# A change to a kernel

A Trainium2 kernel in raw Bass. Each change is traced through the code before it is run; then its result is given, and at the end why.

## The inputs

From the reference program:

~~~python
kernel_name = 'mk_conv_preact_d2_conv_nchw128_4916a9'
~~~

The reference program's inputs, by name, type and shape:

~~~text
x: float32 [8, 128, 256, 256]
L0_conv_w_c1: float32 [128, 512]
L0_conv_b_c1: float32 [128]
L0_conv_bn1_g: float32 [128]
L0_conv_bn1_b: float32 [128]
L0_conv_dw_w: float32 [128, 1, 3, 3]
L0_conv_dw_b: float32 [128]
L0_conv_gn_g: float32 [128]
L0_conv_gn_b: float32 [128]
L0_conv_pw1_w: float32 [128, 128]
L0_conv_pw1_b: float32 [128]
L0_conv_pw2_w: float32 [128, 128]
L0_conv_pw2_b: float32 [128]
L0_conv_w_c2: float32 [512, 128]
L0_conv_b_c2: float32 [512]
L0_conv_bn2_g: float32 [512]
L0_conv_bn2_b: float32 [512]
L1_conv_kernel: float32 [4, 4]
~~~

## The kernel

This version passes the check below. Parts that the changes do not touch are left out, as marked.

~~~python
import numpy as np
import concourse.bass as bass
from concourse import mybir
from contextlib import ExitStack
F32 = mybir.dt.float32
F32R = mybir.dt.float32r
BF16 = mybir.dt.bfloat16
ALU = mybir.AluOpType
ACT = mybir.ActivationFunctionType
AX = mybir.AxisListType
B, C, H, W = 8, 128, 256, 256
HW = H * W
H2, W2 = H // 2, W // 2
HW2 = H2 * W2
GRP = 4
NG = C // GRP
EPS = 1e-5
BANK = 512
TAPS = 9
BN_W = 6
V_BC1, V_BN1G, V_BN1B, V_DWB, V_GNG, V_GNB, V_PW1B, V_PW2B = range(8)
V_BC2, V_BN2G, V_BN2B, V_DWW = 8, 12, 16, 20
V_ALL = V_DWW + TAPS
K_ID = 0
K_G4 = K_ID + C
K_GM = K_G4 + C
K_TM = K_GM + NG
K_HM = K_TM + 4 * 128
K_H1 = K_HM + 2 * 4 * 128
K_ALL = K_H1 + W
HALO_ROWS = 3
Q_STEP = 32
HALO_P = 2 * Q_STEP + 4 * HALO_ROWS
# ... lines 34 to 54 left out
    def __init__(self, engine, semaphore, base=0):
        self.engine, self.semaphore, self.base, self.n = engine, semaphore, base, 0
    def link(self, instruction):
        self.n += 1
        instruction.then_inc(self.semaphore, 1)
        self.engine.wait_ge(self.semaphore, self.base + self.n)
def build(nc, x, vec, wc1, pw1, pw2, wc2, kern, halo_k, const, out):
    z_d = nc.dram_tensor("z_scratch", (C, B, HW2), F32, kind="Internal").ap()
    u_d = nc.dram_tensor("u_scratch", (C, B, HW2), F32, kind="Internal").ap()
    y_d = nc.dram_tensor("y_scratch", (B, C, H, W), F32, kind="Internal").ap()
    with ExitStack() as keep:
        def sbk(name, shape, dt=F32):
            return keep.enter_context(nc.sbuf_tensor(name, shape, dt))
        K = sbk("constants", [128, K_ALL])
        V = sbk("vectors", [128, V_ALL])
        KR = sbk("blur_taps", [128, 16])
        HK = sbk("blur_halo_taps", [128, 4])
# ... lines 72 to 85 left out
        sem = lambda name: keep.enter_context(nc.semaphore(name))
# ... lines 87 to 93 left out
ROWS1 = 16
CH1 = H // ROWS1
NS = 11
AGAIN = 6
LOADS = CH1 + AGAIN
LINKS1 = 5
def conv_position(load):
    return load - AGAIN
def phase_conv1(nc, kp, x, vec, wc1, kern, halo_k, const, z_d):
    K, V, n128 = kp["K"], kp["V"], kp["n128"]
    CW = ROWS1 * W
    ZW = CW // 4
    with ExitStack() as ctx:
        sb = lambda name, shape, dt=F32: ctx.enter_context(nc.sbuf_tensor(name, shape, dt))
        ps = lambda name, shape: ctx.enter_context(nc.psum_tensor(name, shape, F32))
        sem = kp["sem"]
        ring = sb("x_ring", [128, NS, CW])
        stats = sb("x_stats", [128, CH1 * CW // BANK, BN_W])
        w_ph = sb("w_phase", [128, 4, C])
        w_f = sb("w_folded", [128, 4, C])
# ... lines 114 to 139 left out
        s_evac = sem("z_evacuated")
        s_sq = sem("z_squared")
        s_zst = [sem(f"z_stored{i}") for i in range(2)]
        xv = x.rearrange("b c h w -> b c (h w)")
        block = ctx.enter_context(nc.Block())
        def chunk_of(load):
            return load if load < CH1 else load - CH1
        @block.sync
        def _(sp):
            n = 0
            for dst, src in ((K[:], const), (V[:], vec), (w_sub, wc1), (kp["KR"][:], kern),
                             (kp["HK"][:], halo_k)):
                sp.dma_start(dst, src).then_inc(s_const, 16)
            with sp.Fori(0, B) as b:
                for load in range(LOADS):
                    before = load - NS
                    if 0 <= before < AGAIN:
                        sp.wait_ge(s_stat, b * CH1 + before + 1)
                    elif before >= 0:
                        sp.wait_ge(s_conv, b * CH1 + CH1 + conv_position(before) + 1)
                    else:
                        sp.wait_ge(s_conv, b * CH1 + conv_position(load + NS) + 1)
                    c0 = chunk_of(load) * CW
                    sp.dma_start(ring[:, load % NS, :],
                                 xv[bass.ds(b, 1), :, c0:c0 + CW].rearrange("b c n -> c (b n)")
                                 ).then_inc(s_x[load % NS], 16)
        @block.gpsimd
        def _(pool):
            pool.memset(kp["neg_half"][:], -0.5).then_inc(s_set, 1)
            pool.memset(n128[:], 1.0 / C).then_inc(s_set, 1)
            pool.memset(kp["quarter"][:], 1.0 / GRP).then_inc(s_set, 1)
            pool.wait_ge(s_set, 3)
            with pool.Fori(0, B) as b:
                pool.wait_ge(s_ve, b + 1)
                nc.gpsimd.tensor_tensor(rs[:], ve[:], kp["neg_half"][:, 0:1], ALU.pow).then_inc(s_rs, 1)
        @block.vector
        def _(dve):
            dve.wait_ge(s_const, 16 * 5)
            pair = w_sub.rearrange("p (a b) o -> p a b o", b=2)
            nc.vector.tensor_tensor(t_ab[:, 0:2, :], pair[:, :, 0, :], pair[:, :, 1, :], ALU.add).then_inc(s_prep, 1)
            nc.vector.tensor_tensor(t_ab[:, 2:4, :], pair[:, :, 0, :], pair[:, :, 1, :], ALU.subtract).then_inc(s_prep, 1)
            dve.wait_ge(s_prep, 2)
            tp = t_ab.rearrange("p (a b) o -> p a b o", b=2)
            wp = w_ph[:].rearrange("p (a b) o -> p a b o", b=2)
            nc.vector.tensor_tensor(wp[:, :, 0, :], tp[:, :, 0, :], tp[:, :, 1, :], ALU.add).then_inc(s_prep, 1)
            nc.vector.tensor_tensor(wp[:, :, 1, :], tp[:, :, 0, :], tp[:, :, 1, :], ALU.subtract).then_inc(s_prep, 1)
            dve.wait_ge(s_prep, 4)
            nc.vector.tensor_scalar(w_ph[:], w_ph[:], 0.5, None, ALU.mult).then_inc(s_prep, 1)
            dve.wait_ge(s_prep, 5)
            with dve.Fori(0, B) as b:
                for c in range(CH1):
                    dve.wait_ge(s_x[c % NS], b * 32 + 16 * (c // NS + 1))
                    for k in range(CW // BANK):
                        ins = nc.vector.bn_stats(stats[:, c * (CW // BANK) + k, :],
                                                 ring[:, c % NS, k * BANK:(k + 1) * BANK])
                    ins.then_inc(s_stat, 1)
                dve.wait_ge(s_stat, b * CH1 + CH1)
                nc.vector.memset(waiter[:], 0.0)
                nc.vector.bn_aggr(mv[:], stats[:].rearrange("p a b -> p (a b)")).then_inc(s_mv, 1)
                dve.wait_ge(s_mv, b * 2 + 1)
                ch = Chain(dve, s_link, b * LINKS1)
                dve.wait_ge(s_avg, b * 2 + 1)
                ch.link(nc.vector.tensor_copy(kp["x_gmean"][:, bass.ds(b, 1)], small[:, 0:1]))
                ch.link(nc.vector.tensor_copy(kp["x_cmean"][:, bass.ds(b, 1)], mv[:, 0:1]))
                ch.link(nc.vector.tensor_tensor(d[:], mv[:, 0:1], small[:, 0:1], ALU.subtract))
                ch.link(nc.vector.scalar_tensor_tensor(d[:], d[:], d[:], mv[:, 1:2], ALU.mult, ALU.add))
                ch.link(nc.vector.tensor_copy(negb[:], small[:, 0:1]))
                nc.vector.tensor_copy(mv[:, 1:2], d[:]).then_inc(s_mv, 1)
                dve.wait_ge(s_avg, b * 2 + 2)
                nc.vector.tensor_scalar(ve[:], small[:, 1:2], EPS, None, ALU.add).then_inc(s_ve, 1)
                dve.wait_ge(s_rs, b + 1)
                nc.vector.tensor_scalar(w_f[:], w_ph[:], rs[:], None, ALU.mult).then_inc(s_fold, 1)
                dve.wait_ge(s_bmm, b + 1)
                dve.wait_ge(s_sq, b * CH1)
                nc.vector.tensor_scalar(bias[:], small[:, 2:3], -1.0, None, ALU.mult).then_inc(s_bias, 1)
                assert ch.n == LINKS1
        @block.tensor
        def _(pe):
            pe.sem_inc(s_conv, CH1)
            pe.wait_ge(s_const, 16 * 5)
            pe.wait_ge(s_set, 3)
            with pe.Fori(0, B) as b:
                pe.wait_ge(s_mv, b * 2 + 1)
                nc.tensor.matmul(small[:, 0:1], K[:, K_G4:K_G4 + C], mv[:, 0:1], start=True, stop=True).then_inc(s_avg, 1)
                pe.wait_ge(s_mv, b * 2 + 2)
                nc.tensor.matmul(small[:, 1:2], K[:, K_G4:K_G4 + C], mv[:, 1:2], start=True, stop=True).then_inc(s_avg, 1)
                pe.wait_ge(s_fold, b + 1)
                for p in range(4):
                    ins = nc.tensor.matmul(small[:, 2:3], w_f[:, p, :], negb[:], start=(p == 0), stop=(p == 3))
                ins.then_inc(s_bmm, 1)
                for q in range(CH1):
                    load = q + AGAIN
                    pe.wait_ge(s_x[load % NS], b * 32 + 16 * (load // NS + 1))
                    if q >= 3:
                        pe.wait_ge(s_sq, b * CH1 + q - 2)
                    else:
                        pe.wait_ge(s_sq, b * CH1)
                    px = ring[:, load % NS, :].rearrange("c (i a j e) -> c a e i j", a=2, e=2, j=W2)
                    for half in range(2):
                        rows = slice(half * 4, half * 4 + 4)
                        for p in range(4):
                            ins = nc.tensor.matmul(zp[q % 3][:, half * BANK:(half + 1) * BANK],
                                                   w_f[:, p, :], px[:, p // 2, p % 2, rows, :],
                                                   start=(p == 0), stop=(p == 3))
                    ins.then_inc(s_conv, 1)
        @block.scalar
        def _(act):
            zv = z_d.rearrange("c b n -> b c n")
            with act.Fori(0, B) as b:
                act.wait_ge(s_bias, b + 1)
                for q in range(CH1):
                    act.wait_ge(s_conv, b * CH1 + CH1 + q + 1)
                    act.wait_ge(s_zst[q % 2], b * 16 * (CH1 // 2) + 16 * (q // 2))
                    nc.scalar.activation(zt[:, q % 2, :], zp[q % 3][:], ACT.Identity, bias=bias[:],
                                         accum_out=kp["z_sum"][:, bass.ds(b * CH1 + q, 1)]).then_inc(s_evac, 1)
                    act.wait_ge(s_evac, b * CH1 + q + 1)
                    nc.scalar.activation(zp[q % 3][:], zp[q % 3][:], ACT.Square, bias=bias[:],
                                         accum_out=kp["z_sq"][:, bass.ds(b * CH1 + q, 1)]).then_inc(s_sq, 1)
                    chunk = chunk_of(q + AGAIN)
                    act.dma_start(zv[bass.ds(b, 1), :, chunk * ZW:(chunk + 1) * ZW].rearrange("b c n -> c (b n)"),
                                  zt[:, q % 2, :]).then_inc(s_zst[q % 2], 16)
            for i in range(2):
                act.wait_ge(s_zst[i], 16 * B * CH1 // 2)
R2 = BANK // W2
STEPS = H2 // R2
PE_TAPS = 5
LINKS_LN = 6
def phase_mix(nc, kp, pw1, pw2, z_d, u_d):
    K, V, n128, neg_half = kp["K"], kp["V"], kp["n128"], kp["neg_half"]
    gram = kp["gram"]
    DVE_TAPS = TAPS - PE_TAPS
    with ExitStack() as ctx:
        sb = lambda name, shape, dt=F32: ctx.enter_context(nc.sbuf_tensor(name, shape, dt))
        ps = lambda name, shape: ctx.enter_context(nc.psum_tensor(name, shape, F32))
        sem = kp["sem"]
        plane = sb("h_plane", [128, H2 + 2, W2 + 2])
        o_buf = sb("depthwise_out", [128, STEPS, BANK])
        z_in = sb("z_in", [128, 4, BANK])
        diag = sb("tap_diagonals", [128, PE_TAPS, C])
        w1 = sb("pw1_weights", [128, C])
        w1f = sb("pw1_folded", [128, C])
        w2 = sb("pw2_weights", [128, C])
# ... lines 282 to 299 left out
        s_lk = sem("vector_link2")
        s_lk_tap = sem("tap_link")
        s_lk_ln = sem("layer_norm_link")
        s_pow = sem("pow_wanted2")
# ... lines 304 to 316 left out
        s_p2 = sem("pw2_ready")
        s_u = sem("u_ready")
        s_tr = sem("u_transposed_psum")
        s_ut = sem("u_transposed_sbuf")
        s_gm = sem("gram_step_done")
        s_ust = [sem(f"u_stored{i}") for i in range(4)]
        zv = z_d.rearrange("c b n -> b c n")
        uv = u_d.rearrange("c b n -> b c n")
        block = ctx.enter_context(nc.Block())
        def tap(k, j):
            kh, kw = k // 3, k % 3
            return plane[:, j * R2 + kh:j * R2 + kh + R2, kw:kw + W2]
        def rows_of(j):
            return plane[:, 1 + j * R2:1 + (j + 1) * R2, 1:1 + W2]
        @block.sync
        def _(sp):
            sp.dma_start(w1[:], pw1).then_inc(s_w, 16)
            sp.dma_start(w2[:], pw2).then_inc(s_w, 16)
            with sp.Fori(0, B) as b:
                for j in range(STEPS):
                    sp.wait_ge(s_h, b * (STEPS + 1) + j + 1)
                    sp.dma_start(z_in[:, j % 4, :],
                                 zv[bass.ds(b, 1), :, j * BANK:(j + 1) * BANK].rearrange("b c n -> c (b n)")
                                 ).then_inc(s_z[j % 4], 16)
                for j in range(STEPS):
                    sp.wait_ge(s_u, b * STEPS + j + 1)
                    sp.dma_start(uv[bass.ds(b, 1), :, j * BANK:(j + 1) * BANK].rearrange("b c n -> c (b n)"),
                                 u_t[:, j % 4, :]).then_inc(s_ust[j % 4], 16)
            for i in range(4):
                sp.wait_ge(s_ust[i], 16 * B * STEPS // 4)
        @block.gpsimd
        def _(pool):
            pool.memset(plane[:].rearrange("p a b -> p (a b)"), 0.0).then_inc(s_zero, 1)
            pool.memset(u_tr[:, :, :, C:C + 1], 1.0).then_inc(s_zero, 1)
            pool.wait_ge(s_pow, 1)
            nc.gpsimd.tensor_tensor(t[:, 3:4], t[:, 2:3], neg_half[:, 0:1], ALU.pow).then_inc(s_rs, 1)
            with pool.Fori(0, B) as b:
                pool.wait_ge(s_pow, b + 2)
                nc.gpsimd.tensor_tensor(t[:, 3:4], t[:, 2:3], neg_half[:, 0:1], ALU.pow).then_inc(s_rs, 1)
        @block.vector
        def _(dve):
            N = float(B * HW2)
            lk = Chain(dve, s_lk)
            lk.link(nc.vector.memset(gram[:], 0.0))
            lk.link(nc.vector.reduce_sum(t[:, 0:1], kp["z_sum"][:], AX.X))
            lk.link(nc.vector.reduce_sum(t[:, 1:2], kp["z_sq"][:], AX.X))
            lk.link(nc.vector.tensor_scalar(t[:, 0:2], t[:, 0:2], 1.0 / N, None, ALU.mult))
            lk.link(nc.vector.tensor_tensor(t[:, 4:5], t[:, 0:1], t[:, 0:1], ALU.mult))
            lk.link(nc.vector.tensor_tensor(t[:, 4:5], t[:, 1:2], t[:, 4:5], ALU.subtract))
            nc.vector.tensor_scalar(t[:, 2:3], t[:, 4:5], EPS, None, ALU.add).then_inc(s_pow, 1)
            lk.link(nc.vector.tensor_tensor(t[:, 5:6], t[:, 0:1], V[:, V_BC1:V_BC1 + 1], ALU.add))
            lk.link(nc.vector.tensor_tensor(t[:, 6:7], V[:, V_BC1:V_BC1 + 1], t[:, 5:6], ALU.subtract))
            dve.wait_ge(s_rs, 1)
            lk.link(nc.vector.tensor_tensor(bn1_a[:], t[:, 3:4], V[:, V_BN1G:V_BN1G + 1], ALU.mult))
            nc.vector.scalar_tensor_tensor(bn1_d[:], t[:, 6:7], bn1_a[:], V[:, V_BN1B:V_BN1B + 1],
                                           ALU.mult, ALU.add).then_inc(s_bn1, 1)
            for k in range(PE_TAPS):
                nc.vector.tensor_scalar(diag[:, k, :], K[:, K_ID:K_ID + C], V[:, V_DWW + k:V_DWW + k + 1],
                                        None, ALU.mult).then_inc(s_bn1, 1)
            dve.wait_ge(s_w, 32)
            with dve.Fori(0, B) as b:
                taps = Chain(dve, s_lk_tap, b * STEPS * DVE_TAPS)
                for j in range(STEPS):
                    dve.wait_ge(s_dw, b * STEPS + j + 1)
                    for n, k in enumerate(range(PE_TAPS, TAPS)):
                        ins = nc.vector.scalar_tensor_tensor(
                            o_buf[:, j, :].rearrange("p (r c) -> p r c", c=W2), tap(k, j),
                            V[:, V_DWW + k:V_DWW + k + 1],
                            (dw_p[j % 2][:] if n == 0 else o_buf[:, j, :]).rearrange("p (r c) -> p r c", c=W2),
                            ALU.mult, ALU.add)
                        taps.link(ins)
                    nc.vector.bn_stats(bst[:, j, :], o_buf[:, j, :]).then_inc(s_o, 1)
                ln = Chain(dve, s_lk_ln, b * LINKS_LN)
                dve.wait_ge(s_o, (b + 1) * STEPS)
                nc.vector.memset(waiter[:], 0.0)
                ln.link(nc.vector.bn_aggr(mv[:], bst[:].rearrange("p a b -> p (a b)")))
                nc.vector.tensor_tensor(t[:, 0:1], mv[:, 0:1], V[:, V_DWB:V_DWB + 1], ALU.add).then_inc(s_lnm, 1)
                dve.wait_ge(s_lna, b * 2 + 1)
                dve.wait_ge(s_lnm, b * 2 + 1)
                ln.link(nc.vector.tensor_tensor(t[:, 4:5], t[:, 0:1], small[:, 0:1], ALU.subtract))
                ln.link(nc.vector.tensor_tensor(t[:, 5:6], V[:, V_DWB:V_DWB + 1], small[:, 0:1], ALU.subtract))
                nc.vector.scalar_tensor_tensor(t[:, 1:2], t[:, 4:5], t[:, 4:5], mv[:, 1:2],
                                               ALU.mult, ALU.add).then_inc(s_lnm, 1)
                dve.wait_ge(s_lna, b * 2 + 2)
                nc.vector.tensor_scalar(t[:, 2:3], small[:, 1:2], EPS, None, ALU.add).then_inc(s_pow, 1)
                dve.wait_ge(s_rs, b + 2)
                ln.link(nc.vector.tensor_tensor(t[:, 6:7], t[:, 3:4], V[:, V_GNG:V_GNG + 1], ALU.mult))
                ln.link(nc.vector.tensor_scalar(w1f[:], w1[:], t[:, 6:7], None, ALU.mult))
                nc.vector.scalar_tensor_tensor(t[:, 7:8], t[:, 5:6], t[:, 6:7], V[:, V_GNB:V_GNB + 1],
                                               ALU.mult, ALU.add).then_inc(s_ln, 1)
                dve.wait_ge(s_lnb, b + 1)
                nc.vector.tensor_tensor(b1[:], small[:, 2:3], V[:, V_PW1B:V_PW1B + 1], ALU.add).then_inc(s_b1, 1)
                for j in range(STEPS):
                    dve.wait_ge(s_p2, b * STEPS + j + 1)
                    dve.wait_ge(s_ust[j % 4], b * 16 * (STEPS // 4) + 16 * (j // 4))
                    if j >= 4:
                        dve.wait_ge(s_tr, b * STEPS + j - 3)
                    nc.vector.scalar_tensor_tensor(
                        u_t[:, j % 4, :].rearrange("p (r c) -> p r c", c=W2),
                        p2_p[:].rearrange("p (r c) -> p r c", c=W2), V[:, V_PW2B:V_PW2B + 1],
                        rows_of(j), ALU.add, ALU.add).then_inc(s_u, 1)
                dve.wait_ge(s_gm, (b + 1) * STEPS)
                ln.link(nc.vector.tensor_tensor(gram[:], gram[:], g_p[:, 0:C + 1], ALU.add))
                assert ln.n == LINKS_LN
        @block.tensor
        def _(pe):
            pe.wait_ge(s_bn1, 1 + PE_TAPS)
            pe.wait_ge(s_w, 32)
            pe.wait_ge(s_zero, 2)
            with pe.Fori(0, B) as b:
                for j in range(STEPS):
                    pe.wait_ge(s_h, 4 + b * (STEPS + 1) + j + 2)
                    if j >= 2:
                        pe.wait_ge(s_lk_tap, b * STEPS * DVE_TAPS + (j - 2) * DVE_TAPS + 1)
                    else:
                        pe.wait_ge(s_lk_tap, b * STEPS * DVE_TAPS)
                    for k in range(PE_TAPS):
                        ins = nc.tensor.matmul(dw_p[j % 2][:], diag[:, k, :], tap(k, j),
                                               start=(k == 0), stop=(k == PE_TAPS - 1))
                    ins.then_inc(s_dw, 1)
                pe.wait_ge(s_lnm, b * 2 + 1)
                nc.tensor.matmul(small[:, 0:1], n128[:], t[:, 0:1], start=True, stop=True).then_inc(s_lna, 1)
                pe.wait_ge(s_lnm, b * 2 + 2)
                nc.tensor.matmul(small[:, 1:2], n128[:], t[:, 1:2], start=True, stop=True).then_inc(s_lna, 1)
                pe.wait_ge(s_ln, b + 1)
                nc.tensor.matmul(small[:, 2:3], w1[:], t[:, 7:8], start=True, stop=True).then_inc(s_lnb, 1)
                def pw1_step(j):
                    if j >= 2:
                        pe.wait_ge(s_g1, b * STEPS + j - 1)
                    nc.tensor.matmul(p1_p[j % 2][:], w1f[:], o_buf[:, j, :], start=True, stop=True).then_inc(s_p1, 1)
                def pw2_step(j):
                    pe.wait_ge(s_g1, b * STEPS + j + 1)
                    pe.wait_ge(s_u, b * STEPS + j)
                    nc.tensor.matmul(p2_p[:], w2[:], v_t[:, j % 2, :], start=True, stop=True).then_inc(s_p2, 1)
                def transpose_step(j):
                    pe.wait_ge(s_u, b * STEPS + j + 1)
                    if j >= 2:
                        pe.wait_ge(s_ut, b * STEPS + j - 1)
                    for q in range(4):
                        ins = nc.tensor.transpose(tr_p[j % 2][:, q * C:(q + 1) * C],
                                                  u_t[:, j % 4, q * C:(q + 1) * C], K[:, K_ID:K_ID + C])
                    ins.then_inc(s_tr, 1)
                def gram_step(j):
                    pe.wait_ge(s_ut, b * STEPS + j + 1)
                    for q in range(4):
                        ins = nc.tensor.matmul(g_p[:, 0:C + 1], u_tr[:, j % 2, q, 0:C], u_tr[:, j % 2, q, :],
                                               start=(j == 0 and q == 0), stop=(j == STEPS - 1 and q == 3))
                    ins.then_inc(s_gm, 1)
                pw1_step(0)
                for j in range(STEPS + 2):
                    if j + 1 < STEPS:
                        pw1_step(j + 1)
                    if j < STEPS:
                        pw2_step(j)
                    if 1 <= j <= STEPS:
                        transpose_step(j - 1)
                    if j >= 2:
                        gram_step(j - 2)
        @block.scalar
        def _(act):
            act.sem_inc(s_h, 4)
            act.wait_ge(s_bn1, 1)
            act.wait_ge(s_zero, 2)
            with act.Fori(0, B) as b:
                act.wait_ge(s_u, b * STEPS)
                for j in range(STEPS):
                    act.wait_ge(s_z[j % 4], b * 16 * (STEPS // 4) + 16 * (j // 4 + 1))
                    nc.scalar.activation(rows_of(j), z_in[:, j % 4, :].rearrange("p (r c) -> p r c", c=W2),
                                         ACT.Gelu, scale=bn1_a[:], bias=bn1_d[:]).then_inc(s_h, 1)
                act.wait_ge(s_h, 4 + b * (STEPS + 1) + STEPS)
                act.sem_inc(s_h, 1)
                act.wait_ge(s_b1, b + 1)
                def evacuate(j):
                    act.wait_ge(s_tr, b * STEPS + j + 1)
                    if j >= 2:
                        act.wait_ge(s_gm, b * STEPS + j - 1)
                    nc.scalar.activation(u_tr[:, j % 2, :, 0:C], tr_p[j % 2][:].rearrange("p (q c) -> p q c", c=C),
                                         ACT.Copy).then_inc(s_ut, 1)
                for j in range(STEPS):
                    act.wait_ge(s_p1, b * STEPS + j + 1)
                    if j >= 2:
                        act.wait_ge(s_p2, b * STEPS + j - 1)
                    nc.scalar.activation(v_t[:, j % 2, :], p1_p[j % 2][:], ACT.Gelu, bias=b1[:]).then_inc(s_g1, 1)
                    if j >= 1:
                        evacuate(j - 1)
                evacuate(STEPS - 1)
ROWS3 = 16
UNITS3 = H // ROWS3
UW = ROWS3 * W // 4
def phase_conv2(nc, kp, wc2, x, u_d, y_d):
    K, V, neg_half, gram = kp["K"], kp["V"], kp["neg_half"], kp["gram"]
    bn2_a, bn2_d = kp["bn2_a"], kp["bn2_d"]
    with ExitStack() as ctx:
        sb = lambda name, shape, dt=F32: ctx.enter_context(nc.sbuf_tensor(name, shape, dt))
        ps = lambda name, shape: ctx.enter_context(nc.psum_tensor(name, shape, F32))
# ... lines 512 to 530 left out
        s_rs = sem("rstd_ready3")
        s_bn2 = sem("bn2_ready")
        s_x = [sem(f"x_in{i}") for i in range(4)]
        s_u = [sem(f"u_in_loaded{i}") for i in range(4)]
        s_mm = sem("conv2_half_done")
        s_ge = sem("gelu2_half_done")
        s_bf = sem("pair_sums_done")
        s_half = sem("residual_added")
        s_y = sem("y_ready")
        s_sq = sem("y_squared")
        s_yst = [sem(f"y_stored{i}") for i in range(4)]
        uv = u_d.rearrange("c b n -> b c n")
        xv = x.rearrange("b c h w -> b c (h w)")
        yv = y_d.rearrange("b c h w -> b c (h w)")
        XW = ROWS3 * W
        block = ctx.enter_context(nc.Block())
        @block.sync
        def _(sp):
            sp.dma_start(w[:], wc2).then_inc(s_w, 16)
            with sp.Fori(0, B) as b:
                for k in range(UNITS3):
                    i = k % 4
                    sp.wait_ge(s_mm, b * 2 * UNITS3 + 2 * k + 2)
                    sp.dma_start(u_t[:, i, :], uv[bass.ds(b, 1), :, k * UW:(k + 1) * UW].rearrange("b c n -> c (b n)")
                                 ).then_inc(s_u[i], 16)
                    sp.wait_ge(s_yst[i], b * 16 * (UNITS3 // 4) + 16 * (k // 4))
                    sp.dma_start(x_t[:, i, :], xv[bass.ds(b, 1), :, k * XW:(k + 1) * XW].rearrange("b c n -> c (b n)")
                                 ).then_inc(s_x[i], 16)
        @block.gpsimd
        def _(pool):
            pool.wait_ge(s_v, 5)
            nc.gpsimd.tensor_tensor(t4[:, 2, :], t4[:, 1, :], neg_half[:, 0:4], ALU.pow).then_inc(s_rs, 1)
            pool.sem_inc(s_bf, 2)
            with pool.Fori(0, B) as b:
                for k in range(UNITS3):
                    pool.wait_ge(s_ge, b * 2 * UNITS3 + 2 * k + 4)
                    pool.wait_ge(s_y, b * UNITS3 + k + 1)
                    gp = g_t[:, k % 2].rearrange("p (a b) n -> p a b n", b=2)
                    nc.gpsimd.tensor_tensor(s_t[:, k % 2, 0:2, :], gp[:, :, 0, :], gp[:, :, 1, :], ALU.add)
                    nc.gpsimd.tensor_tensor(s_t[:, k % 2, 2:4, :], gp[:, :, 0, :], gp[:, :, 1, :],
                                            ALU.subtract).then_inc(s_bf, 1)
        @block.vector
        def _(dve):
            N = float(B * HW2)
            lk = Chain(dve, s_lk)
            dve.sem_inc(s_y, 2)
            lk.link(nc.vector.memset(ones[:], 1.0))
            lk.link(nc.vector.tensor_scalar(neg_gm[:], kp["x_gmean"][:], -1.0, None, ALU.mult))
            nc.vector.tensor_scalar(mean_u[:], gram[:, C:C + 1], 1.0 / N, None, ALU.mult).then_inc(s_v, 1)
            dve.wait_ge(s_p, 1)
            nc.vector.tensor_copy(mean_row[:], cp[0][0:1, 0, 0:C]).then_inc(s_v, 1)
            dve.wait_ge(s_p, 2)
            nc.vector.scalar_tensor_tensor(cov[:], gram[:, 0:C], 1.0 / N, cp[0][:, 1, 0:C],
                                           ALU.mult, ALU.subtract).then_inc(s_v, 1)
            dve.wait_ge(s_p, 3)
            nc.vector.tensor_tensor(prod[:], w[:], cp[0][:, 2, :], ALU.mult).then_inc(s_v, 1)
            dve.wait_ge(s_p, 4)
            b2 = V[:, V_BC2:V_BC2 + 4]
            lk.link(nc.vector.tensor_tensor(t4[:, 0, :], cp[0][:, 3, 0:4], b2, ALU.add))
            nc.vector.tensor_scalar(t4[:, 1, :], cp[0][:, 3, 4:8], EPS, None, ALU.add).then_inc(s_v, 1)
            lk.link(nc.vector.tensor_tensor(t4[:, 3, :], b2, t4[:, 0, :], ALU.subtract))
            dve.wait_ge(s_rs, 1)
            lk.link(nc.vector.tensor_tensor(bn2_a[:], t4[:, 2, :], V[:, V_BN2G:V_BN2G + 4], ALU.mult))
            lk.link(nc.vector.tensor_tensor(t4[:, 4, :], t4[:, 3, :], bn2_a[:], ALU.mult))
            nc.vector.tensor_tensor(bn2_d[:], t4[:, 4, :], V[:, V_BN2B:V_BN2B + 4], ALU.add).then_inc(s_bn2, 1)
            with dve.Fori(0, B) as b:
                for k in range(UNITS3):
                    i = k % 4
                    dve.wait_ge(s_bf, b * UNITS3 + k + 3)
                    dve.wait_ge(s_x[i], b * 16 * (UNITS3 // 4) + 16 * (k // 4 + 1))
                    xp = x_t[:, i, :].rearrange("c (i a j e) -> c a e i j", a=2, e=2, j=W2)
                    sums = s_t[:, k % 2].rearrange("c s (i j) -> c s i j", j=W2)
                    for a in range(2):
                        for e in range(2):
                            ins = nc.vector.scalar_tensor_tensor(xp[:, a, e], sums[:, 2 * a], 0.5, xp[:, a, e],
                                                                 ALU.mult, ALU.add)
                    ins.then_inc(s_half, 1)
                    dve.wait_ge(s_half, b * UNITS3 + k + 1)
                    for a in range(2):
                        for e in range(2):
                            ins = nc.vector.scalar_tensor_tensor(xp[:, a, e], sums[:, 2 * a + 1], (0.5, -0.5)[e],
                                                                 xp[:, a, e], ALU.mult, ALU.add)
                    ins.then_inc(s_y, 1)
        @block.tensor
        def _(pe):
            pe.sem_inc(s_mm, 8)
            pe.wait_ge(s_w, 16)
            pe.wait_ge(s_v, 1)
            nc.tensor.matmul(cp[0][0:1, 0, 0:C], mean_u[:], K[:, K_ID:K_ID + C], start=True, stop=True).then_inc(s_p, 1)
            pe.wait_ge(s_v, 2)
            nc.tensor.matmul(cp[0][:, 1, 0:C], mean_row[:], mean_row[:], start=True, stop=True).then_inc(s_p, 1)
            pe.wait_ge(s_v, 3)
            nc.tensor.matmul(cp[0][:, 2, :], cov[:], w[:], start=True, stop=True).then_inc(s_p, 1)
            pe.wait_ge(s_v, 4)
            for s in range(4):
                nc.tensor.matmul(cp[0][:, 3, s:s + 1], w[:, s * C:(s + 1) * C], mean_u[:], start=True, stop=True)
                ins = nc.tensor.matmul(cp[0][:, 3, 4 + s:5 + s], prod[:, s * C:(s + 1) * C], ones[:], start=True, stop=True)
            ins.then_inc(s_p, 1)
            pe.wait_ge(s_bn2, 1)
            with pe.Fori(0, B) as b:
                for k in range(UNITS3):
                    i = k % 4
                    pe.wait_ge(s_u[i], b * 16 * (UNITS3 // 4) + 16 * (k // 4 + 1))
                    for h in range(2):
                        pe.wait_ge(s_ge, b * 2 * UNITS3 + 2 * k + h + 1)
                        for s in range(4):
                            ins = nc.tensor.matmul(cp[h][:, s, :], w[:, s * C:(s + 1) * C],
                                                   u_t[:, i, h * BANK:(h + 1) * BANK], start=True, stop=True)
                        ins.then_inc(s_mm, 1)
        @block.scalar
        def _(act):
            act.sem_inc(s_ge, 2)
            act.wait_ge(s_bn2, 1)
            with act.Fori(0, B) as b:
                def finish(k):
                    i = k % 4
                    act.wait_ge(s_y, b * UNITS3 + k + 3)
                    nc.scalar.activation(junk[:], x_t[:, i, :], ACT.Square, bias=neg_gm[:, bass.ds(b, 1)],
                                         accum_out=kp["y_sq"][:, bass.ds(b, 1), k]).then_inc(s_sq, 1)
                    act.wait_ge(s_sq, b * UNITS3 + k + 1)
                    act.dma_start(yv[bass.ds(b, 1), :, k * XW:(k + 1) * XW].rearrange("b c n -> c (b n)"),
                                  x_t[:, i, :]).then_inc(s_yst[i], 16)
                for k in range(UNITS3):
                    act.wait_ge(s_bf, b * UNITS3 + k + 1)
                    for h in range(2):
                        act.wait_ge(s_mm, b * 2 * UNITS3 + 2 * k + h + 9)
                        for s in range(4):
                            more = {"accum_out": kp["ll_sum"][:, bass.ds(b, 1), 2 * k + h]} if s == 0 else {}
                            ins = nc.scalar.activation(g_t[:, k % 2, s, h * BANK:(h + 1) * BANK], cp[h][:, s, :],
                                                       ACT.Gelu, scale=bn2_a[:, s:s + 1], bias=bn2_d[:, s:s + 1], **more)
                        ins.then_inc(s_ge, 1)
                    if k >= 1:
                        finish(k - 1)
                finish(UNITS3 - 1)
            for i in range(4):
                act.wait_ge(s_yst[i], 16 * B * UNITS3 // 4)
PADW = W + 4
BODY4 = 8
UNITS4 = B * NG
HCH = 16
def phase_blur(nc, kp, y_d, out):
    K, neg_half = kp["K"], kp["neg_half"]
    nm_b, rs_b = kp["nm_b"], kp["rs_b"]
    LAST = UNITS4 // BODY4 - 1
    with ExitStack() as ctx:
        sb = lambda name, shape, dt=F32: ctx.enter_context(nc.sbuf_tensor(name, shape, dt))
        ps = lambda name, shape: ctx.enter_context(nc.psum_tensor(name, shape, F32))
        sem = kp["sem"]
        band = sb("band", [128, 4, 128])
        band_hi = sb("band_hi", [128, 4, 128], F32R)
        band_lo = sb("band_lo", [128, 4, 128], F32R)
        cross = sb("cross", [128, 2, 128])
        cross_r = sb("cross_parts", [128, 2, 128], F32R)
        one_img = sb("ones_padded", [128, PADW])
        field = sb("blurred_ones", [128, 2, W])
# ... lines 686 to 708 left out
        s_o = sem("out_half_ready")
        s_st = [sem(f"out_stored{i}") for i in range(2)]
        yv = y_d.rearrange("b c h w -> (b c) h w")
        ov = out.rearrange("b c h w -> (b c) h w")
        block = ctx.enter_context(nc.Block())
        def load(sp, n, slot):
            for t in range(2):
                sp.dma_start(y_t[:, slot, t], yv[bass.ds(n * GRP, GRP), t * 128:(t + 1) * 128, :].rearrange(
                    "c p w -> p c w")).then_inc(s_in[slot], 16)
        def load_halo(sp, q, slot):
            for part in range(3):
                for kw in range(4):
                    lo, hi = max(0, 2 - kw), min(W, W + 2 - kw)
                    p0 = part * Q_STEP + kw * HALO_ROWS
                    sp.dma_start(halo[p0:p0 + HALO_ROWS, slot, :, lo:hi],
                                 yv[bass.ds(q * HCH, HCH), 126:126 + HALO_ROWS, lo + kw - 2:hi + kw - 2].rearrange(
                                     "c p w -> p c w")).then_inc(s_hin[slot], 16)
        @block.sync
        def _(sp):
            for n in range(4):
                load(sp, n, n)
            sp.wait_ge(s_set, 4)
            load_halo(sp, 0, 0)
            load_halo(sp, 1, 1)
            def body(it, last):
                for i in range(BODY4):
                    n = it * BODY4 + i
                    sp.wait_ge(s_o, n * 2 + 2)
                    for t in range(2):
                        sp.dma_start(ov[bass.ds(n * GRP, GRP), t * 128:(t + 1) * 128, :].rearrange("c p w -> p c w"),
                                     o_t[:, i % 2, t]).then_inc(s_st[i % 2], 16)
                    if not (last and i >= 4):
                        load(sp, n + 4, i % 4)
                    if i % 4 == 1 and not last:
                        sp.wait_ge(s_hlo, it * 2 + i // 4 + 1)
                        load_halo(sp, it * 2 + i // 4 + 2, i // 4)
            with sp.Fori(0, LAST) as it:
                body(it, False)
            body(LAST, True)
            for i in range(2):
                sp.wait_ge(s_st[i], 32 * UNITS4 // 2)
        @block.gpsimd
        def _(pool):
            pool.memset(y_hi[:].bitcast(F32), 0.0).then_inc(s_set, 1)
            pool.memset(y_lo[:].bitcast(F32), 0.0).then_inc(s_set, 1)
            pool.memset(halo[:], 0.0).then_inc(s_set, 1)
            pool.memset(one_img[:], 0.0).then_inc(s_set, 1)
            pool.wait_ge(s_set, 4)
            pool.memset(one_img[:, 2:2 + W], 1.0).then_inc(s_set, 1)
            pool.wait_ge(s_v, 3)
            nc.gpsimd.tensor_tensor(st[:, 6, :], st[:, 5, :], neg_half[:, 0:B], ALU.pow).then_inc(s_rs, 1)
            def halo_rest(q, slot):
                pool.wait_ge(s_hhi, q + 1)
                part = slice(Q_STEP, Q_STEP + 4 * HALO_ROWS)
                nc.gpsimd.tensor_tensor(halo_r[part, slot], halo[part, slot], halo_r[part, slot].bitcast(F32),
                                        ALU.subtract).then_inc(s_hlo, 1)
                pool.wait_ge(s_hlo, q + 1)
            pool.wait_ge(s_rs, 1)
            halo_rest(0, 0)
            def body(it, last):
                for i in range(BODY4):
                    pool.wait_ge(s_hi, it * BODY4 + i + 1)
                    nc.gpsimd.tensor_tensor(
                        y_lo[:, i % 2, :, 2:2 + W], y_t[:, i % 4].rearrange("p t c w -> p (t c) w"),
                        y_hi[:, i % 2, :, 2:2 + W].bitcast(F32), ALU.subtract).then_inc(s_lo, 1)
                    if i % 4 == 2 and not (last and i > 4):
                        pool.wait_ge(s_lo, it * BODY4 + i + 1)
                        halo_rest(it * 2 + i // 4 + 1, (i // 4 + 1) % 2)
            with pool.Fori(0, LAST) as it:
                body(it, False)
            body(LAST, True)
        @block.scalar
        def _(act):
            def split_halo(loaded, slot):
                act.wait_ge(s_hin[slot], loaded)
                nc.scalar.activation(halo_r[:, slot], halo[:, slot], ACT.Copy).then_inc(s_hhi, 1)
            act.wait_ge(s_set, 3)
            split_halo(12 * 16, 0)
            def body(it, last):
                for i in range(BODY4):
                    n = it * BODY4 + i
                    act.wait_ge(s_in[i % 4], it * 64 + 32 * (i // 4 + 1))
                    act.wait_ge(s_mm, n * 2 + 6)
                    nc.scalar.activation(y_hi[:, i % 2, :, 2:2 + W], y_t[:, i % 4].rearrange("p t c w -> p (t c) w"),
                                         ACT.Copy).then_inc(s_hi, 1)
                    if i % 4 == 2 and not (last and i > 4):
                        nxt = i // 4 + 1
                        split_halo((it + nxt // 2 + 1) * (12 * 16), nxt % 2)
            with act.Fori(0, LAST) as it:
                body(it, False)
            body(LAST, True)
        @block.vector
        def _(dve):
            lk = Chain(dve, s_lk)
            NCH = float(HW)
# ... lines 804 to 825 left out
            for kw in range(4):
                for kh in range(4):
                    mask = K[:, K_TM + kh * 128:K_TM + (kh + 1) * 128]
                    scalar = kp["KR"][:, kh * 4 + kw:kh * 4 + kw + 1]
                    if kh == 0:
                        lk.link(nc.vector.tensor_scalar(band[:, kw, :], mask, scalar, None, ALU.mult))
                    else:
                        lk.link(nc.vector.scalar_tensor_tensor(band[:, kw, :], mask, scalar, band[:, kw, :],
                                                               ALU.mult, ALU.add))
            for t in range(2):
                for kh in range(4):
                    mask = K[:, K_HM + (t * 4 + kh) * 128:K_HM + (t * 4 + kh + 1) * 128]
                    scalar = kp["HK"][:, kh:kh + 1]
                    if kh == 0:
                        lk.link(nc.vector.tensor_scalar(cross[:, t, :], mask, scalar, None, ALU.mult))
                    else:
                        lk.link(nc.vector.scalar_tensor_tensor(cross[:, t, :], mask, scalar, cross[:, t, :],
                                                               ALU.mult, ALU.add))
            lk.link(nc.vector.tensor_copy(band_hi[:], band[:]))
            lk.link(nc.vector.tensor_tensor(band_lo[:], band[:], band_hi[:].bitcast(F32), ALU.subtract))
            lk.link(nc.vector.tensor_copy(cross_r[:], cross[:]))
            third = slice(2 * Q_STEP, 3 * Q_STEP)
            nc.vector.tensor_tensor(cross_r[third], cross[third], cross_r[third].bitcast(F32),
                                    ALU.subtract).then_inc(s_v, 1)
            dve.wait_ge(s_p, 3)
            for t in range(2):
                ins = nc.vector.tensor_copy(field[:, t, :], yp[1 + t][:, 0, :])
            ins.then_inc(s_ready, 1)
            dve.wait_ge(s_ready, 1)
            def body(it, last):
                for i in range(BODY4):
                    n = it * BODY4 + i
                    col = n
                    for t in range(2):
                        dve.wait_ge(s_mm, n * 2 + t + 9)
                        if t == 0:
                            dve.wait_ge(s_st[i % 2], it * (32 * BODY4 // 2) + 32 * (i // 2))
                        res = o_t[:, i % 2, t]
                        nc.vector.scalar_tensor_tensor(
                            res, field[:, t:t + 1, :].to_broadcast([128, GRP, W]),
                            nm_b[:].rearrange("p b g -> p (b g)")[:, bass.ds(col, 1)],
                            yp[2 * (i % 2) + t][:], ALU.mult, ALU.add).then_inc(s_ev, 1)
                        dve.wait_ge(s_ev, n * 2 + t + 5)
                        nc.vector.scalar_tensor_tensor(
                            res, res, rs_b[:].rearrange("p b g -> p (b g)")[:, bass.ds(col, 1)],
                            y_t[:, i % 4, t], ALU.mult, ALU.add).then_inc(s_o, 1)
            with dve.Fori(0, LAST) as it:
                body(it, False)
            body(LAST, True)
        @block.tensor
        def _(pe):
            pe.sem_inc(s_mm, 8)
            small = yp[0][:].rearrange("p c w -> p (c w)")
            pe.wait_ge(s_v, 2)
            nc.tensor.matmul(small[:, 0:2 * B], K[:, K_G4:K_G4 + C], st[:, 2:4, :].rearrange("p a b -> p (a b)"),
                             start=True, stop=True).then_inc(s_p, 1)
            pe.wait_ge(s_v, 4)
            nc.tensor.matmul(small[:, 512:512 + 2 * B * NG], kp["quarter"][:], spread[:].rearrange("p j b g -> p (j b g)"),
                             start=True, stop=True).then_inc(s_p, 1)
            pe.wait_ge(s_v, 5)
            pe.wait_ge(s_set, 5)
            for t in range(2):
                for kw in range(4):
                    nc.tensor.matmul(yp[1 + t][:, 0, :], band[:, kw, :], one_img[:, kw:kw + W],
                                     start=(kw == 0), stop=False)
                ins = nc.tensor.matmul(yp[1 + t][:, 0, :], cross[0:4 * HALO_ROWS, t, :],
                                       K[0:4 * HALO_ROWS, K_H1:K_H1 + W], start=False, stop=True)
            ins.then_inc(s_p, 1)
            pe.sem_inc(s_ev, 4)
            pe.wait_ge(s_ready, 1)
            def body(it, last):
                for i in range(BODY4):
                    n = it * BODY4 + i
                    pe.wait_ge(s_lo, n + 1)
                    if i % 4 == 0:
                        pe.wait_ge(s_hlo, it * 2 + i // 4 + 1)
                    for t in range(2):
                        pe.wait_ge(s_ev, n * 2 + t + 1)
                        dst = [yp[2 * (i % 2) + t][:, 2 * c:2 * c + 2, :] for c in range(2)]
                        src = lambda y, c, kw: y[:, i % 2, t * GRP + 2 * c:t * GRP + 2 * c + 2, kw:kw + W]
                        for kw in range(4):
                            for wt, y in ((band_hi, y_hi), (band_hi, y_lo), (band_lo, y_hi)):
                                for c in range(2):
                                    nc.tensor.matmul(dst[c], wt[:, kw, :], src(y, c, kw),
                                                     start=(kw == 0 and wt is band_hi and y is y_hi), stop=False)
                        for c in range(2):
                            ch = (i % 4) * GRP + 2 * c
                            ins = nc.tensor.matmul(dst[c], cross_r[0:HALO_P, t, :],
                                                   halo_r[:, i // 4, ch:ch + 2, :], start=False, stop=True)
                        ins.then_inc(s_mm, 1)
            with pe.Fori(0, LAST) as it:
                body(it, False)
            body(LAST, True)
def kernel(x, L0_conv_w_c1, L0_conv_b_c1, L0_conv_bn1_g, L0_conv_bn1_b, L0_conv_dw_w, L0_conv_dw_b,
# ... lines 920 to 923 left out
    def a(v):
        return np.asarray(v)
    def halo_taps():
        taps = a(L1_conv_kernel)[::-1, ::-1]
        rows = np.zeros((128, 4), np.float32)
        for q in range(3):
            for kw in range(4):
                for r in range(HALO_ROWS):
                    rows[q * Q_STEP + kw * HALO_ROWS + r] = taps[:, kw]
        return rows
# ... lines 934 to 951 left out
    args = [nc.dram_tensor(k, v.shape, mybir.dt.from_np(v.dtype), kind="ExternalInput").ap()
            for k, v in arrays.items()]
    out = nc.dram_tensor("out", (B, C, H, W), F32, kind="ExternalOutput").ap()
# ... lines 955 to 958 left out
~~~

## The check

Each version is built for the chip and then run in the instruction-level simulator with its race detector on. The run must end, and the outputs must be finite and agree with the reference within bounds. A version can fail by a data race, a semaphore race, a deadlock, NaN or inf, wrong values, a read of memory that it has not written, or a refusal by the build. The simulator fills memory that was never written with NaN and refuses most reads of bytes that still belong to an earlier tile.

## Change 1, to the kernel above

~~~diff
--- before.py
+++ after.py
@@ -210,7 +210,7 @@
                 dve.wait_ge(s_rs, b + 1)
                 nc.vector.tensor_scalar(w_f[:], w_ph[:], rs[:], None, ALU.mult).then_inc(s_fold, 1)
                 dve.wait_ge(s_bmm, b + 1)
-                dve.wait_ge(s_sq, b * CH1)
+                dve.wait_ge(s_sq, b * CH1 + 3)
                 nc.vector.tensor_scalar(bias[:], small[:, 2:3], -1.0, None, ALU.mult).then_inc(s_bias, 1)
                 assert ch.n == LINKS1
         @block.tensor
@@ -230,10 +230,7 @@
                 for q in range(CH1):
                     load = q + AGAIN
                     pe.wait_ge(s_x[load % NS], b * 32 + 16 * (load // NS + 1))
-                    if q >= 3:
-                        pe.wait_ge(s_sq, b * CH1 + q - 2)
-                    else:
-                        pe.wait_ge(s_sq, b * CH1)
+                    pe.wait_ge(s_sq, b * CH1 + q + 1)
                     px = ring[:, load % NS, :].rearrange("c (i a j e) -> c a e i j", a=2, e=2, j=W2)
                     for half in range(2):
                         rows = slice(half * 4, half * 4 + 4)
@@ -245,11 +242,14 @@
         @block.scalar
         def _(act):
             zv = z_d.rearrange("c b n -> b c n")
+            act.sem_inc(s_sq, 3)
+            for i in range(2):
+                act.sem_inc(s_zst[i], 16)
             with act.Fori(0, B) as b:
                 act.wait_ge(s_bias, b + 1)
                 for q in range(CH1):
                     act.wait_ge(s_conv, b * CH1 + CH1 + q + 1)
-                    act.wait_ge(s_zst[q % 2], b * 16 * (CH1 // 2) + 16 * (q // 2))
+                    act.wait_ge(s_zst[q % 2], b * 16 * (CH1 // 2) + 16 * (q // 2 + 1))
                     nc.scalar.activation(zt[:, q % 2, :], zp[q % 3][:], ACT.Identity, bias=bias[:],
                                          accum_out=kp["z_sum"][:, bass.ds(b * CH1 + q, 1)]).then_inc(s_evac, 1)
                     act.wait_ge(s_evac, b * CH1 + q + 1)
@@ -259,7 +259,7 @@
                     act.dma_start(zv[bass.ds(b, 1), :, chunk * ZW:(chunk + 1) * ZW].rearrange("b c n -> c (b n)"),
                                   zt[:, q % 2, :]).then_inc(s_zst[q % 2], 16)
             for i in range(2):
-                act.wait_ge(s_zst[i], 16 * B * CH1 // 2)
+                act.wait_ge(s_zst[i], 16 + 16 * B * CH1 // 2)
 R2 = BANK // W2
 STEPS = H2 // R2
 PE_TAPS = 5
@@ -343,7 +343,7 @@
                     sp.dma_start(uv[bass.ds(b, 1), :, j * BANK:(j + 1) * BANK].rearrange("b c n -> c (b n)"),
                                  u_t[:, j % 4, :]).then_inc(s_ust[j % 4], 16)
             for i in range(4):
-                sp.wait_ge(s_ust[i], 16 * B * STEPS // 4)
+                sp.wait_ge(s_ust[i], 16 + 16 * B * STEPS // 4)
         @block.gpsimd
         def _(pool):
             pool.memset(plane[:].rearrange("p a b -> p (a b)"), 0.0).then_inc(s_zero, 1)
@@ -374,6 +374,8 @@
                 nc.vector.tensor_scalar(diag[:, k, :], K[:, K_ID:K_ID + C], V[:, V_DWW + k:V_DWW + k + 1],
                                         None, ALU.mult).then_inc(s_bn1, 1)
             dve.wait_ge(s_w, 32)
+            for i in range(4):
+                dve.sem_inc(s_ust[i], 16)
             with dve.Fori(0, B) as b:
                 taps = Chain(dve, s_lk_tap, b * STEPS * DVE_TAPS)
                 for j in range(STEPS):
@@ -408,7 +410,7 @@
                 nc.vector.tensor_tensor(b1[:], small[:, 2:3], V[:, V_PW1B:V_PW1B + 1], ALU.add).then_inc(s_b1, 1)
                 for j in range(STEPS):
                     dve.wait_ge(s_p2, b * STEPS + j + 1)
-                    dve.wait_ge(s_ust[j % 4], b * 16 * (STEPS // 4) + 16 * (j // 4))
+                    dve.wait_ge(s_ust[j % 4], b * 16 * (STEPS // 4) + 16 * (j // 4 + 1))
                     if j >= 4:
                         dve.wait_ge(s_tr, b * STEPS + j - 3)
                     nc.vector.scalar_tensor_tensor(
@@ -428,8 +430,6 @@
                     pe.wait_ge(s_h, 4 + b * (STEPS + 1) + j + 2)
                     if j >= 2:
                         pe.wait_ge(s_lk_tap, b * STEPS * DVE_TAPS + (j - 2) * DVE_TAPS + 1)
-                    else:
-                        pe.wait_ge(s_lk_tap, b * STEPS * DVE_TAPS)
                     for k in range(PE_TAPS):
                         ins = nc.tensor.matmul(dw_p[j % 2][:], diag[:, k, :], tap(k, j),
                                                start=(k == 0), stop=(k == PE_TAPS - 1))
@@ -446,7 +446,8 @@
                     nc.tensor.matmul(p1_p[j % 2][:], w1f[:], o_buf[:, j, :], start=True, stop=True).then_inc(s_p1, 1)
                 def pw2_step(j):
                     pe.wait_ge(s_g1, b * STEPS + j + 1)
-                    pe.wait_ge(s_u, b * STEPS + j)
+                    if j >= 1:
+                        pe.wait_ge(s_u, b * STEPS + j)
                     nc.tensor.matmul(p2_p[:], w2[:], v_t[:, j % 2, :], start=True, stop=True).then_inc(s_p2, 1)
                 def transpose_step(j):
                     pe.wait_ge(s_u, b * STEPS + j + 1)
@@ -478,7 +479,6 @@
             act.wait_ge(s_bn1, 1)
             act.wait_ge(s_zero, 2)
             with act.Fori(0, B) as b:
-                act.wait_ge(s_u, b * STEPS)
                 for j in range(STEPS):
                     act.wait_ge(s_z[j % 4], b * 16 * (STEPS // 4) + 16 * (j // 4 + 1))
                     nc.scalar.activation(rows_of(j), z_in[:, j % 4, :].rearrange("p (r c) -> p r c", c=W2),
@@ -547,13 +547,15 @@
         @block.sync
         def _(sp):
             sp.dma_start(w[:], wc2).then_inc(s_w, 16)
+            for i in range(4):
+                sp.sem_inc(s_yst[i], 16)
             with sp.Fori(0, B) as b:
                 for k in range(UNITS3):
                     i = k % 4
                     sp.wait_ge(s_mm, b * 2 * UNITS3 + 2 * k + 2)
                     sp.dma_start(u_t[:, i, :], uv[bass.ds(b, 1), :, k * UW:(k + 1) * UW].rearrange("b c n -> c (b n)")
                                  ).then_inc(s_u[i], 16)
-                    sp.wait_ge(s_yst[i], b * 16 * (UNITS3 // 4) + 16 * (k // 4))
+                    sp.wait_ge(s_yst[i], b * 16 * (UNITS3 // 4) + 16 * (k // 4 + 1))
                     sp.dma_start(x_t[:, i, :], xv[bass.ds(b, 1), :, k * XW:(k + 1) * XW].rearrange("b c n -> c (b n)")
                                  ).then_inc(s_x[i], 16)
         @block.gpsimd
@@ -663,7 +665,7 @@
                         finish(k - 1)
                 finish(UNITS3 - 1)
             for i in range(4):
-                act.wait_ge(s_yst[i], 16 * B * UNITS3 // 4)
+                act.wait_ge(s_yst[i], 16 + 16 * B * UNITS3 // 4)
 PADW = W + 4
 BODY4 = 8
 UNITS4 = B * NG
@@ -746,7 +748,7 @@
                 body(it, False)
             body(LAST, True)
             for i in range(2):
-                sp.wait_ge(s_st[i], 32 * UNITS4 // 2)
+                sp.wait_ge(s_st[i], 32 + 32 * UNITS4 // 2)
         @block.gpsimd
         def _(pool):
             pool.memset(y_hi[:].bitcast(F32), 0.0).then_inc(s_set, 1)
@@ -852,6 +854,8 @@
                 ins = nc.vector.tensor_copy(field[:, t, :], yp[1 + t][:, 0, :])
             ins.then_inc(s_ready, 1)
             dve.wait_ge(s_ready, 1)
+            for i in range(2):
+                dve.sem_inc(s_st[i], 32)
             def body(it, last):
                 for i in range(BODY4):
                     n = it * BODY4 + i
@@ -859,7 +863,7 @@
                     for t in range(2):
                         dve.wait_ge(s_mm, n * 2 + t + 9)
                         if t == 0:
-                            dve.wait_ge(s_st[i % 2], it * (32 * BODY4 // 2) + 32 * (i // 2))
+                            dve.wait_ge(s_st[i % 2], it * (32 * BODY4 // 2) + 32 * (i // 2 + 1))
                         res = o_t[:, i % 2, t]
                         nc.vector.scalar_tensor_tensor(
                             res, field[:, t:t + 1, :].to_broadcast([128, GRP, W]),
~~~

### Trace

1. The diff by hunk, without judgement.
 - conv1 vector: wait on `s_sq` before writing `bias` becomes `b * CH1 + 3`.
 - conv1 tensor: both branches become `pe.wait_ge(s_sq, b * CH1 + q + 1)`, which guards `zp[q % 3]`.
 - conv1 scalar: `act.sem_inc(s_sq, 3)`, `act.sem_inc(s_zst[i], 16)`; the `s_zst` waits rise by 16, the final one too.
 - mix: `dve.sem_inc(s_ust[i], 16)`, `s_ust` waits rise by 16; the `else` wait on `s_lk_tap` goes (`dw_p`); `pw2_step(0)` loses its `s_u` wait (`p2_p`); ACT loses `act.wait_ge(s_u, b * STEPS)` (`plane`).
 - conv2: `sp.sem_inc(s_yst[i], 16)`, waits rise by 16 (`x_t`).
 - blur: `dve.sem_inc(s_st[i], 32)`, waits rise by 32 (`o_t`).

2. conv1 `bias`. The offset of 3 comes from ACT before its loop. At b=0 the wait is 3, met by the offset alone. At b=1 it is 19, so 16 real Squares. At b=7 it is 115, so 112 real. This equals the former `b * CH1`, and the overwrite of `bias` still follows every ACT read of it in the previous batch. It closes.

3. conv1 `zp`, steady part. For q >= 3 the new wait is `b*16 + q + 1`, less 3 gives `b*16 + q - 2`, the old number. At b=0: q=0 waits 1, q=1 waits 2, q=2 waits 3, all met by the offset; q=3 waits 4, so Square 0 has finished with `zp[0]`. At q=15 it waits 16, so 13 Squares (0..12), and Square 12 held `zp[0]`. Batch 0 is sound.

4. conv1 `zp`, batch boundary. Does the three-slot distance carry over from one batch to the next? CH1 is 16 and 16 is not a multiple of 3, and the slot is `q % 3`, restarting at 0. The last users in batch 0 are q=13 in `zp[1]`, q=14 in `zp[2]`, q=15 in `zp[0]`.
 - b=1, q=0: wait 17, real 14, so Squares 0..13 are complete. The matmul with `start=(p == 0)` overwrites `zp[0]`, whose last user is q=15. Squares 14 and 15 are not covered.
 - b=1, q=1: wait 18, real 15; `zp[1]` was last used by q=13, covered.
 - b=1, q=2: wait 19, real 16; `zp[2]` was last used by q=14, covered.
 So the first trip of each later batch lacks two counts. The old `else: pe.wait_ge(s_sq, b * CH1)` demanded all 16.

5. Can another chain order ACT's q=15 work before that PE write? PE waits at b=1, before q=0, on `s_mv` 3 and 4, `s_fold` 2, and `s_x[6]`.
 - `s_mv` and `s_fold` come from DVE. DVE's batch 1 part before `s_fold` waits on `s_x`, `s_stat`, `s_mv`, `s_link`, `s_avg`, `s_rs`. None is incremented by ACT. Its own `s_sq` wait of 19 stands after `dve.wait_ge(s_bmm, b + 1)`, so after `s_fold`, and leads to `s_bias`, which only ACT waits for.
 - `s_rs` comes from Pool, which waits on `s_ve` from DVE.
 - `s_x` comes from SP loads, gated by `s_stat` (DVE) and `s_conv` (PE). Load 10 of batch 1 waits for `16 + 15 + 1 = 32`, the 16th real convolution; that is PE's finish at q=15, which precedes ACT's reads instead of following them.
 - `s_avg` and `s_bmm` are PE's own.
 The only ACT-derived fact is `s_sq` >= 17, which gives Squares up to 13. Nothing orders ACT's Identity and in-place Square on `zp[0]` at q=15 before PE's write at b=1, q=0. The two are on different engines and the same banks; the Trainium skill's PSUM page says such simultaneous access by TensorE and ScalarE is a collision that the hardware does not arbitrate. In typical timing 16 chunks of statistics lie between, so the values may come out right, but time is not an order. The same gap recurs for b=2 to 7.

6. `s_zst`. ACT adds 16 first, then at q=0 waits 16, at q=2 waits 32 (store 0 landed), at b=1, q=0 waits 144, less 16 is 128, all eight stores. Final 1040 = 16 + 1024. Each store on a slot follows a wait for the previous one, so partial counts do not mix. The Trainium skill's DMA page says a DMA semaphore must be 0 at first DMA use; here it stands at 16. Whether the builder or simulator enforces that is not shown; it stays an open risk, and the same holds for `s_ust`, `s_yst` and `s_st`.

7. `s_ust`. DVE adds 16 before its loop; SP stores only after `s_u`, a later DVE increment. STEPS is 32: b=0, j=0 waits 16, j=4 waits 32, b=1, j=0 waits 144. Final 16 + 1024. The amounts agree.

8. Removed mix waits. Could PE at b=1, j=0 overwrite `dw_p[0]` while DVE reads it? PE in batch 0 ran `transpose_step(31)`, which waits `s_u` >= 32; DVE issues that write after all its taps, each completed by `taps.link`. This covers j=0 and j=1. `pw2_step(0)` on `p2_p` is covered by the same wait. For `plane`, ACT's `evacuate(31)` waits `s_tr` >= 32, which PE raises after `s_u` >= 32, so every `rows_of(j)` read has finished. All three close.

9. `s_yst`: SP adds 16, then k=0 waits 16, k=4 waits 32, b=1, k=0 waits 80, real 64. ACT stores follow `s_y`, which follows `s_x` from SP's later load, so the offset comes first. Final 528 = 16 + 512. `s_st`: each unit gives 32; i=0 waits 32, i=2 waits 64, it=1, i=0 waits 160, real 128. Final 4128 = 32 + 4096. SP's stores follow `s_o` from DVE, after the offset. Both are consistent.

10. Deadlock check: every offset is added before its engine's first dependent wait, and no wait exceeds the total. No space or shape changes.

11. Weighing. The offset on `s_sq` turns the batch-start wait into a plain distance of three, while the `q % 3` slots restart with 16 chunks per batch. PE's write of `zp[0]` at b=1, q=0 and ACT's accesses of q=15 are unordered by any semaphore. That is found with the race detector on whatever the timing. Second is the unconfirmed risk of DMA semaphores that are non-zero at first use. The forecast is a data race in PSUM in conv1.

Verdict before the run: it fails with a data race (chance of passing: 8 in 100).

### Result

The version failed with a data race.

~~~text
PsumBankConflict: PSUM bank conflict (core 0): PE WRITE(z_psum0) and the earlier Activation WRITE(z_psum0) both use PSUM bank 0, partitions 0-31, and nothing orders them: the earlier instruction is Activation instruction #47 and engine PE is only synchronized with Activation instructions through #41.
Prior Instruction I-1032 : ACT Activation out=[dt.float32@z_psum0_set:[[1024, 128], [1, 1024]], dt.float32@z_sq_set:R[Activation_tmp_1030][[128, 128], [1, 1]]] in=[dt.float32@z_psum0_set:[[1024, 128], [1, 1024]], dt.float32@z_bias_set:[[1, 128], [1, 1]], 1, 0] func=ActivationFunctionType.Square  update:S[z_squared]++1
Current Instruction I-493 :  PE Matmult wait:S[z_squared]>=R[PE_tmp_490] out=[dt.float32@z_psum0_set:[[1024, 128], [1, 512]]] in=[dt.float32@x_ring_set+24576:[[45056, 128], [512, 4], [2, 128]], dt.float32@w_folded_set:[[512, 128], [1, 128]]] start_tensor_calc=True stop_tensor_calc=False tile_size=(128, 128) tile_position=(0, 0) 
~~~

## Trying a fix

Step 4 found this fault and step 5 found no other order. Activation #47 is batch 0's q=15 Square on `z_psum0`; #41 is Square 13, all that PE's wait for 17 covers. A repair must restore all three slots' drain at batch start.

~~~diff
--- before.py
+++ after.py
@@ -231,5 +231,5 @@
                     load = q + AGAIN
                     pe.wait_ge(s_x[load % NS], b * 32 + 16 * (load // NS + 1))
-                    pe.wait_ge(s_sq, b * CH1 + q + 1)
+                    pe.wait_ge(s_sq, b * CH1 + max(q + 1, 3))
                     px = ring[:, load % NS, :].rearrange("c (i a j e) -> c a e i j", a=2, e=2, j=W2)
                     for half in range(2):
~~~

With the offset of 3, q = 0, 1 and 2 now wait for all `b * CH1` real Squares, and q = 3 onward keeps the distance of three. Batch 0 still starts on the offset alone, so no deadlock arises. The other rings have 2 or 4 slots, which divide their counts. The remaining risk is a fault hidden behind the first: DMA semaphores offset before first use, or a wait removed in the mix phase. Chance of passing: 86 in 100.

The patched version passed the check.

The run confirms that a wait of 19 at b=1, q=0 orders `zp[0]`, and that the offsets and removed waits pass together; no hunk was tested alone, and nothing ran on a chip. It cures the fault, giving up only the unsafe overlap with Squares 14 and 15. Only `zp[0]` lacked an order; its last user, Square 15, is the last of the batch, so the wait for it drains all three slots. "2 or 4 slots" misses `x_ring`: `NS` is 11, dividing its 22 loads.

## Why change 1 failed

The rule, from the message, is that accesses by two engines to one PSUM bank and partition quadrant need an order. The three-step distance gives it inside one batch, but not for `zp[0]` at q=0 of the next one, because the slot index restarts. Before the change, `pe.wait_ge(s_sq, b * CH1)` under `else` demanded every Square of the earlier batches.

On a chip. Here batch 1's later loads, statistics and weight fold lie between PE's q=15 matmuls, which ACT's accesses follow, and PE's next write of `zp[0]`, so overlap on a chip is possible in principle but improbable; not run.

The trace in hindsight. The forecast before the first run was right. Step 4 decided it with its counts at the batch boundary, and step 5 supplied the missing half by ruling out every other chain; the counts and the missing order hold. Step 5's aside that 16 chunks of statistics lie between is wrong: loads 0 to 9 of batch 1 wait only for the convolutions q=5 to 14 of batch 0, so only chunks 10 to 15 must come after PE's q=15. The patched version keeps all the offsets and removed waits of steps 6 to 9, so the check accepts them together. Step 6's doubt about DMA semaphores that start at 16 or 32 is thus settled for the build and simulator only; on the chip it stays open against the Trainium skill's rule that such a semaphore be 0 at first DMA use.

To carry over. When a wait on a rotating PSUM slot is rewritten as a fixed distance behind a pre-incremented semaphore, check the first trips of the second outer iteration, where the slot index restarts and the trip count (16) is no multiple of the slot count (3).
